# A change to a kernel

A Trainium2 kernel in Tile for eight cores. Each change is traced through the code before it is run; then its result is given, and at the end why.

## The inputs

From the reference program:

~~~python
kernel_name = 'mk_adaln_d1_jaxref_r8_5e3a0b'
~~~

The reference program's inputs, by name, type and shape, before any split over the cores:

~~~text
L0_attn_x: bfloat16 [4, 1024, 128]
L0_attn_W_q: bfloat16 [128, 128]
L0_attn_W_k: bfloat16 [128, 128]
L0_attn_W_v: bfloat16 [128, 128]
L0_attn_W_o: bfloat16 [128, 128]
L0_ffn_sg: bfloat16 [352, 128]
L0_ffn_su: bfloat16 [352, 128]
L0_ffn_sd: bfloat16 [128, 352]
L0_ffn_rg: bfloat16 [7, 352, 128]
L0_ffn_ru: bfloat16 [7, 352, 128]
L0_ffn_rd: bfloat16 [7, 128, 352]
L0_ffn_wr: bfloat16 [7, 128]
L0_ffn_rb: bfloat16 [7]
L0_c: bfloat16 [4, 128]
L0_wmod: bfloat16 [128, 768]
~~~

## The kernel

This version passes the check below.

~~~python
import numpy as np
import ml_dtypes
import concourse.bass as bass
import concourse.tile as tile
from concourse import mybir
BF = mybir.dt.bfloat16
F32 = mybir.dt.float32
I32 = mybir.dt.int32
U32 = mybir.dt.uint32
ALU = mybir.AluOpType
ACT = mybir.ActivationFunctionType
AX = mybir.AxisListType
NT = 22
I_DIM = 352
EPS = 1e-5
def input_shard_spec():
    return {
        "L0_attn_x": (("core_a", "core_b"), None, None),
        "L0_c": (("core_a", "core_b"), None),
    }
def _tables():
    bf = ml_dtypes.bfloat16
    d = 8
    inv = 10000.0 ** (-2.0 * np.arange(4, dtype=np.float64) / d)
    pos = np.arange(1024, dtype=np.float64)
    ang = pos[None, :] * inv[:, None]
    cos = np.cos(ang)
    sin = np.sin(ang)
    ck = np.zeros((128, 1024))
    sk = np.zeros((128, 1024))
    for p in range(128):
        i = (p % 8) // 2
        ck[p] = cos[i]
        sk[p] = -sin[i] if p % 2 == 0 else sin[i]
    ktab = np.concatenate([ck[:, :512], sk[:, :512], ck[:, 512:], sk[:, 512:]], axis=1).astype(bf)
    sc = 1.0 / np.sqrt(8.0)
    qtab = np.zeros((2, 128, 64 + 512 * 2))
    k = np.arange(128)[:, None]
    i = np.arange(64)[None, :]
    for par in range(2):
        qtab[par, :, 0:64] = np.where(k <= 2 * i + par, 0.0, -30000.0)
        for g in range(2):
            sl = slice(512 * g + par, 512 * g + 512, 2)
            qtab[par, :, 64 + 512 * g : 320 + 512 * g] = ck[:, sl] * sc
            qtab[par, :, 320 + 512 * g : 576 + 512 * g] = sk[:, sl] * sc
    qtab = qtab.astype(bf)
    cst = np.zeros((128, 128 + 128 + 16 + 8))
    cst[:, 0:128] = np.eye(128)
    for p in range(128):
        cst[p ^ 1, 128 + p] = 1.0
        cst[p, 256 + p // 8] = 1.0
    cst[:, 272:280] = np.arange(8)[None, :]
    return ktab, qtab, cst.astype(bf)
def kernel(tc, ins, outs):
    nc = tc.nc
    out = outs[0]
    V, S, G, T = nc.vector, nc.scalar, nc.gpsimd, nc.tensor
    ktab_np, qtab_np, cst_np = _tables()
    ktab_d = nc.inline_tensor(ktab_np, name="ktab")
    qtab_d = nc.inline_tensor(qtab_np, name="qtab")
    cst_d = nc.inline_tensor(cst_np, name="cst")
    x_in = ins["L0_attn_x"]
    with (
        tc.sbuf_pool(name="const", bufs=1) as cp,
        tc.sbuf_pool(name="work", bufs=2) as wp,
        tc.sbuf_pool(name="pp", bufs=8) as pp,
        tc.psum_pool(name="acc", bufs=1) as ap,
        tc.psum_pool(name="aux", bufs=1) as xp,
    ):
        NOSYNC = mybir.DependencyInfo(mybir.DependencyClass.NoSync, mybir.DependencyReason.DATA)
        def after(a, b):
            tc.add_manual_dep(a.ins, b.ins.name, NOSYNC, reason="order")
        flip = [0, None]
        def aux(shape, dt=F32, name="aux"):
            flip[0] ^= 1
            if flip[1] is not None and flip[0]:
                return flip[1].tile(shape, dt, tag="ax", name=name)
            return xp.tile(shape, dt, tag="aux", name=name)
        zz = cp.tile([128, 288], BF, name="zz")
        V.memset(zz[:], 0.0)
        parp = T.snap(T.partition_id() % 2)
        hp_cm = tc.psum_pool(name="hp", bufs=6)
        hp = hp_cm.__enter__()
        def head(shape, dt=F32, name="head"):
            return hp.tile(shape, dt, tag="hp", name=name)
        wmt = head([128, 512], name="warm")
        def warm(n):
            for _ in range(n):
                T.matmul(wmt[:, 0:256], zz[:, 0:128], zz[:, 0:256], start=True, stop=True)
        warm(14)
        xt = cp.tile([128, 2, 2, 2, 128], BF, name="xt")
        xv = x_in[0, :, :].rearrange("(f k p j) d -> f k p j d", f=2, k=2, j=2)
        cst = cp.tile([128, 280], BF, name="cst")
        cT = cp.tile([128, 1], BF, name="cT")
        wmod = cp.tile([128, 768], BF, name="wmod")
        wnat = cp.tile([128, 4, 128], BF, name="wnat")
        ktab = cp.tile([128, 2, 2, 512], BF, name="ktab")
        qtab = cp.tile([128, 1088], BF, name="qtab")
        xq = cp.tile([128, 4, 128], BF, name="xq")
        gT = cp.tile([128, 1, NT * 128], BF, name="gT")
        uT = cp.tile([128, 1, NT * 128], BF, name="uT")
        dnat = cp.tile([128, NT * 128], BF, name="dnat")
        dsc = cp.tile([128, NT * 128], BF, name="dsc")
        dT = cp.tile([128, NT, 128], BF, name="dT")
        usp = cp.tile([128, 12, 128], BF, name="usp")
        wr = cp.tile([16, 128], BF, name="wr")
        rb = cp.tile([128, 8], BF, name="rb")
        epst = cp.tile([128, 1], F32, name="epst")
        V.memset(epst[:], EPS)
        V.memset(wr[:], 0.0)
        V.memset(rb[:], -1e30)
        sp = nc.sync
        S.dma_start(out=cT[:], in_=ins["L0_c"][:, :].rearrange("o d -> d o"))
        S.dma_start(out=wmod[:, 0:256], in_=ins["L0_wmod"][:, 0:256])
        S.preload_act_table_set("natural_log_exp_and_others")
        for k in range(2):
            sp.dma_start(out=xt[:, 0, k, :, :], in_=xv[0, k])
        wn = ["L0_attn_W_q", "L0_attn_W_k", "L0_attn_W_v", "L0_attn_W_o"]
        sp.dma_start(out=cst[:], in_=cst_d[:, :])
        sp.dma_start(out=wnat[:, 1, :], in_=ins[wn[1]][:, :])
        for i in (0, 2):
            sp.dma_start(out=wnat[:, i, :], in_=ins[wn[i]][:, :])
        pid = sp.partition_id()
        par = sp.snap(pid % 2)
        ktv = ktab_d[:, :].rearrange("p (f c t) -> p f c t", f=2, c=2)
        sp.dma_start(out=ktab[:, 0, :, :], in_=ktv[:, 0, :, :])
        sp.dma_start(out=qtab[:, 0:576], in_=qtab_d[bass.ds(par, 1), :, 0:576].squeeze(0))
        sp.dma_start(out=wmod[:, 256:768], in_=ins["L0_wmod"][:, 256:768])
        for k in range(2):
            sp.dma_start(out=xt[:, 1, k, :, :], in_=xv[1, k])
        sp.dma_start(out=ktab[:, 1, :, :], in_=ktv[:, 1, :, :])
        sp.dma_start(out=qtab[:, 576:1088], in_=qtab_d[bass.ds(par, 1), :, 576:1088].squeeze(0))
        sp.dma_start(out=wnat[:, 3, :], in_=ins[wn[3]][:, :])
        xqv = x_in[0, :, :].rearrange("(b p two) d -> two p b d", two=2, p=128)
        sp.dma_start(out=xq[:], in_=xqv[bass.ds(par, 1), :, :, :].squeeze(0))
        sp.dma_start(out=wr[0:7, :], in_=ins["L0_ffn_wr"][:, :])
        sp.dma_start(out=rb[:, 0:7], in_=ins["L0_ffn_rb"][:].unsqueeze(0).to_broadcast([128, 7]))
        sp.dma_start(out=dnat[:, 0:352], in_=ins["L0_ffn_sd"][:, :])
        sp.dma_start(
            out=dnat[:, 352:2816].rearrange("h (e i) -> h e i", e=7),
            in_=ins["L0_ffn_rd"][:, :, :].rearrange("e h i -> h e i"),
        )
        for t, s_, r_ in ((gT, "L0_ffn_sg", "L0_ffn_rg"), (uT, "L0_ffn_su", "L0_ffn_ru")):
            sp.dma_start_transpose(out=t[:, :, 0:352], in_=ins[s_][:, :])
            sp.dma_start_transpose(out=t[:, :, 352:2816], in_=ins[r_][:, :, :].rearrange("e i h -> (e i) h"))
        ident = cst[:, 0:128]
        perm = cst[:, 128:256]
        hmask = cst[:, 256:272]
        iota8 = cst[:, 272:280]
        hmf = cp.tile([128, 16], F32, name="hmf")
        G.tensor_copy(hmf[:], hmask)
        maskd = qtab[:, 0:64]
        sg = cp.tile([128, 3], F32, name="sg")
        sc = cp.tile([128, 2], BF, name="sc")
        S.activation(sg[:, 0:1], cT[:], ACT.Exp, scale=-1.0)
        S.activation(sg[:, 1:2], sg[:, 0:1], ACT.Ln, bias=1.0)
        S.activation(sg[:, 2:3], sg[:, 1:2], ACT.Exp, scale=-1.0)
        V.tensor_tensor(sg[:, 0:1], sg[:, 2:3], cT[:], ALU.mult)
        V.tensor_copy(sc[:, 0:1], sg[:, 0:1])
        V.tensor_tensor(sc[:, 1:2], sg[:, 0:1], sc[:, 0:1], ALU.subtract)
        mod = cp.tile([128, 6], F32, name="mod")
        modc = cp.tile([128, 4], F32, name="modc")
        def mod_part(i0, i1):
            pm = aux([128, 512], name="pm")
            for i in range(i0, i1):
                T.matmul(pm[:, 2 * i : 2 * i + 2], wmod[:, i * 128 : i * 128 + 128], sc[:], start=True, stop=True)
            V.tensor_reduce(mod[:, i0:i1], pm[:, 2 * i0 : 2 * i1].rearrange("p (i t) -> p i t", t=2), AX.X, ALU.add)
        mod_part(0, 2)
        V.tensor_scalar(modc[:, 0:1], mod[:, 1:2], 1.0, None, ALU.add)
        pw = ap.tile([128, 5, 128], BF, tag="acc", name="pw")
        wT = cp.tile([128, 5, 128], BF, name="wT")
        for i, (k, m) in enumerate(((1, ident), (1, perm), (0, ident), (0, perm), (2, ident))):
            T.transpose(pw[:, i, :], wnat[:, k, :], m)
        warm(4)
        S.activation(wT[:, 0:2, :], pw[:, 0:2, :], ACT.Copy)
        S.activation(wT[:, 2:5, :], pw[:, 2:5, :], ACT.Copy)
        hT = cp.tile([128, 1024], BF, name="hT")
        kT = cp.tile([128, 1024], BF, name="kT")
        vau = cp.tile([128, 8, 16, 9], BF, name="vau")
        qm = cp.tile([128, 2, 16, 256], BF, name="qm")
        pz4 = [cp.tile([128, 4, 256], BF, name=f"pz4_{i}") for i in range(3)]
        pz16 = [cp.tile([128, 16, 128], BF, name=f"pz16_{i}") for i in range(2)]
        G.memset(vau[:], 1.0)
        for t in pz4 + pz16:
            G.memset(t[:, :, 0:64], 0.0)
        def front(hf):
            st = wp.tile([128, 4, 6], F32, name="st")
            mv = wp.tile([128, 4, 2], F32, name="mv")
            rs = wp.tile([128, 4], F32, name="rs")
            rr = wp.tile([128, 4], F32, name="rr")
            mr = wp.tile([128, 1], F32, name="mr")
            xh = wp.tile([128, 4, 128], BF, name="xh")
            xf = xt[:, hf, :, :, :].rearrange("p k j d -> p (k j) d")
            for k in range(4):
                V.bn_stats(st[:, k, :], xf[:, k, :])
            for k in range(4):
                V.bn_aggr(mv[:, k, :], st[:, k, :])
            S.activation(rr[:], mv[:, :, 1], ACT.Ln, bias=epst[:, 0:1])
            S.activation(rs[:], rr[:], ACT.Exp, scale=-0.5)
            if hf == 0:
                pts = [head([128, 2, 128], BF, name="pt")[:] for _ in range(2)]
                V.scalar_tensor_tensor(mr[:], mv[:, 3, 0:1], -1.0, rs[:, 3:4], ALU.mult, ALU.mult)
                S.activation(xh[:, 3, :], xf[:, 3, :], ACT.Identity, scale=rs[:, 3:4], bias=mr[:])
            else:
                ptb = aux([128, 4, 128], BF, name="pt")
                pts = [ptb[:, 0:2, :], ptb[:, 2:4, :]]
            for k in range(4):
                if hf or k < 3:
                    V.tensor_scalar(xh[:, k, :], xf[:, k, :], mv[:, k, 0:1], rs[:, k : k + 1], ALU.subtract, ALU.mult)
                T.transpose(pts[k // 2][:, k % 2, :], xh[:, k, :], ident)
            if hf == 0:
                warm(5)
            h0 = hf * 512
            for k in range(2):
                dst = hT[:, h0 + k * 256 : h0 + k * 256 + 256].rearrange("p (t j) -> p j t", j=2)
                if hf == 0 and k == 1:
                    S.activation(dst, pts[k], ACT.Identity, scale=modc[:, 0:1], bias=mod[:, 0:1])
                else:
                    V.tensor_scalar(dst, pts[k], modc[:, 0:1], mod[:, 0:1], ALU.mult, ALU.add)
            yield
            def pair(wi, rhs, tc_, ts_, dst, names, late=False):
                if hf == 0 and not late:
                    pa_ = head([128, 256], name="pk")[:]
                    pb_ = head([128, 256], name="pk")[:]
                else:
                    pb = aux([128, 2, 256], name="pk")
                    pa_, pb_ = pb[:, 0, :], pb[:, 1, :]
                T.matmul(pa_, wT[:, wi, :], rhs, start=True, stop=True)
                T.matmul(pb_, wT[:, wi + 1, :], rhs, start=True, stop=True)
                if hf == 0 and not late:
                    warm(5)
                t1 = wp.tile([128, 256], BF, name=names + "1")
                t2 = wp.tile([128, 256], BF, name=names + "2")
                a_ = V.tensor_tensor(t1[:], pa_, tc_, ALU.mult)
                if hf == 0 and not late:
                    S.activation(t2[:], pb_, ACT.Copy)
                    V.tensor_tensor(t2[:], t2[:], ts_, ALU.mult)
                else:
                    V.tensor_tensor(t2[:], pb_, ts_, ALU.mult)
                V.tensor_tensor(dst, t1[:], t2[:], ALU.add)
                return a_
            def kpart(k):
                c = h0 + k * 256
                tb = ktab[:, hf, :, k * 256 : k * 256 + 256]
                return pair(0, hT[:, c : c + 256], tb[:, 0, :], tb[:, 1, :], kT[:, c : c + 256], "k", late=(k == 1))
            q3 = wp.tile([128, 256], BF, name="q3")
            def qpart():
                o = 64 + 512 * hf
                return pair(2, hT[:, bass.ds(parp + h0, 256, step=2)], qtab[:, o : o + 256], qtab[:, o + 256 : o + 512], q3[:], "q")
            def mask(h):
                if hf == 0 and h == 3:
                    return S.activation(qm[:, hf, h, :], q3[:], ACT.Copy, scale=hmf[:, 3:4])
                return V.tensor_scalar(qm[:, hf, h, :], q3[:], hmask[:, h : h + 1], None, ALU.mult)
            def vpart():
                pv = aux([128, 4, 128], name="pv")
                for k in range(4):
                    T.matmul(pv[:, k, :], hT[:, h0 + k * 128 : h0 + k * 128 + 128], wT[:, 4, :], start=True, stop=True)
                dst = vau[:, hf * 4 : hf * 4 + 4, :, 0:8]
                src = pv[:].rearrange("p k (h d) -> p k h d", d=8)
                if hf == 0:
                    S.activation(dst, src, ACT.Copy)
                else:
                    V.tensor_copy(dst, src)
            if hf == 0:
                kpart(0)
                qpart()
                ms = [mask(h) for h in range(4)]
                vpart()
                for h in range(4, 16):
                    mask(h)
                after(kpart(1), ms[2])
            else:
                qpart()
                yield
                for h0_ in range(0, 16, 4):
                    for h in range(h0_, h0_ + 4):
                        mask(h)
                    yield
                kpart(0)
                yield
                vpart()
                yield
                kpart(1)
                yield
        cnt = {"z4": 0, "z16": 0}
        last_exp = [None]
        last_sc = [None]
        def attention(g, hooks={}):
            q0 = g * 256
            acc = ap.tile([128, 512], F32, tag="acc", name="acc")
            jobs = []
            for kt in (0, 2, 3, 1) if g == 0 else range(8):
                w = 256 - max(0, 64 * kt - q0)
                nh = 2 * (512 // w)
                for h0 in range(0, 16, nh):
                    jobs.append((kt, h0, nh, w))
            def score(job):
                kt, h0, nh, w = job
                nb = nh // 2
                scp = big([128, 2, 512], name="scp")
                diag = 64 * kt >= g * 256
                bias = []
                for a in range(2 if diag else 0):
                    bias.append(T.matmul(
                        scp[:, a, 0 : nb * w].rearrange("p (b c) -> p b c", b=nb)[:, :, 0:64],
                        ident,
                        maskd.unsqueeze(1).to_broadcast([128, nb, 64]),
                        start=True, stop=False, skip_group_check=True,
                    ))
                for i in range(nh):
                    last_sc[0] = T.matmul(
                        scp[:, i // nb, (i % nb) * w : (i % nb) * w + w],
                        kT[:, kt * 128 : kt * 128 + 128],
                        qm[:, g, h0 + i, 256 - w : 256],
                        start=not diag, stop=True, skip_group_check=diag,
                    )
                    if diag:
                        after(last_sc[0], bias[i // nb])
                return scp
            nxt = score(jobs[0])
            z0 = T.matmul(acc[:, 0:288], zz[:, 0:128], zz[:, 0:288], start=True, stop=True)
            after(z0, last_sc[0])
            for ji, (kt, h0, nh, w) in enumerate(jobs):
                scp = nxt
                nb = nh // 2
                c0 = 256 - w
                odd = c0 % 128 == 64
                pad = 64 if odd else 0
                if odd:
                    if nh == 4:
                        P = pz4[cnt["z4"] % 3]
                        cnt["z4"] += 1
                    else:
                        P = pz16[cnt["z16"] % 2]
                        cnt["z16"] += 1
                else:
                    P = pp.tile([128, nh, w], BF, tag="P", name="P")
                last_exp[0] = S.activation(
                    P[:, :, pad : pad + w].rearrange("p (a b) c -> p a b c", a=2),
                    scp[:, :, 0 : nb * w].rearrange("p a (b c) -> p a b c", b=nb),
                    ACT.Exp,
                )
                if ji + 1 < len(jobs):
                    nxt = score(jobs[ji + 1])
                for h in hooks.get(ji, ()):
                    h()
                cb = c0 - pad
                for i in range(nh):
                    for b in range(2):
                        if 128 * b < cb:
                            continue
                        a0 = b * 144 + (h0 + i) * 9
                        mm = T.matmul(
                            acc[:, a0 : a0 + 9],
                            P[:, i, 128 * b - cb : 128 * b - cb + 128],
                            vau[:, kt, h0 + i, :],
                            start=False, stop=False, skip_group_check=True,
                        )
                        after(mm, z0)
            return acc
        NEWTON = 1.0 / 16.0
        wrT = cp.tile([128, 8], F32, name="wrT")
        woT = cp.tile([128, 1, 128], BF, name="woT")
        identf = cp.tile([128, 128], F32, name="identf")
        def late_mod():
            mod_part(2, 6)
            G.tensor_copy(identf[:], ident)
            G.tensor_scalar(modc[:, 1:2], mod[:, 4:5], 1.0, NEWTON, ALU.add, ALU.mult)
            gs = cp.tile([128, 2], F32, name="gs")
            gg = cp.tile([128, 2], F32, name="gg")
            gv = mod[:].rearrange("p (a b) -> p a b", b=3)[:, :, 2]
            G.tensor_scalar(gs[:], gv, 0.0, 2.0, ALU.is_ge, ALU.mult)
            G.tensor_scalar(gs[:], gs[:], -1.0, None, ALU.add)
            G.tensor_tensor(gg[:], gs[:], gv, ALU.mult)
            G.tensor_scalar(gg[:], gg[:], 0.25, None, ALU.max)
            G.tensor_tensor(modc[:, 2:4], gg[:], gs[:], ALU.mult)
            wos = cp.tile([128, 128], BF, name="wos")
            V.tensor_scalar(wos[:], wnat[:, 3, :], modc[:, 2:3], None, ALU.mult)
            V.tensor_scalar(dsc[:], dnat[:], modc[:, 3:4], None, ALU.mult)
            sp.dma_start_transpose(out=woT[:], in_=wos[:])
            wrb = cp.tile([128, 1, 16], BF, name="wrb")
            sp.dma_start_transpose(out=wrb[:], in_=wr[:])
            sp.dma_start_transpose(out=dT[:], in_=dsc[:])
            G.tensor_copy(wrT[:], wrb[:, 0, 0:8])
            G.memset(usp[:], 0.0)
            for i, (t, o) in enumerate(((2, 96), (5, 64), (8, 32), (13, 96), (16, 64), (19, 32))):
                G.tensor_copy(usp[:, 2 * i, 0:o], uT[:, 0, t * 128 : t * 128 + o])
                G.tensor_copy(usp[:, 2 * i + 1, o:128], uT[:, 0, t * 128 + o : t * 128 + 128])
        res = {}
        def chain(g, acc, b0, nb):
            bs = range(nb)
            av = acc[:, b0 * 144 : (b0 + nb) * 144].rearrange("p (b h e) -> p b h e", b=nb, e=9)
            rec = wp.tile([128, nb, 16], F32, name="rec")
            V.reciprocal(rec[:], av[:, :, :, 8])
            o = wp.tile([128, nb, 16, 8], BF, name="o")
            V.tensor_tensor(o[:], av[:, :, :, 0:8], rec[:].unsqueeze(3).to_broadcast([128, nb, 16, 8]), ALU.mult)
            yield
            po = aux([128, nb, 128], BF, name="po")
            for b in bs:
                T.transpose(po[:, b, :], o[:, b, :, :].rearrange("p h d -> p (h d)"), ident)
            oT = wp.tile([128, nb, 128], BF, name="oT")
            V.tensor_copy(oT[:], po[:])
            pa = aux([128, nb, 128], name="pa")
            for b in bs:
                T.matmul(pa[:, b, :], oT[:, b, :], woT[:, 0, :], start=True, stop=True)
            x1 = wp.tile([128, nb, 128], F32, name="x1", bufs=3)
            V.tensor_tensor(x1[:], pa[:], xq[:, 2 * g + b0 : 2 * g + b0 + nb, :], ALU.add)
            st = wp.tile([128, nb, 6], F32, name="st2")
            mv = wp.tile([128, nb, 2], F32, name="mv2")
            ve = wp.tile([128, nb], F32, name="ve2")
            for b in bs:
                V.bn_stats(st[:, b, :], x1[:, b, :])
            for b in bs:
                V.bn_aggr(mv[:, b, :], st[:, b, :])
            V.tensor_scalar_add(ve[:], mv[:, :, 1], EPS)
            y = wp.tile([128, nb], F32, name="ry")
            t = wp.tile([128, nb], F32, name="rt")
            yi = wp.tile([128, nb], I32, name="ryi")
            V.tensor_scalar(yi[:], ve[:].bitcast(I32), 1, None, ALU.logical_shift_right)
            V.tensor_scalar(y[:].bitcast(I32), yi[:], -1.0, float(0x5F3759DF), ALU.mult, ALU.add)
            for cc in (-3.0, -12.0):
                for b in bs:
                    V.scalar_tensor_tensor(t[:, b : b + 1], y[:, b : b + 1], ve[:, b : b + 1], y[:, b : b + 1], ALU.mult, ALU.mult)
                V.scalar_tensor_tensor(y[:], t[:], cc, y[:], ALU.add, ALU.mult)
            xh = wp.tile([128, nb, 128], F32, name="xh2")
            p2 = aux([128, nb, 128], F32, name="p2")
            for b in bs:
                V.tensor_scalar(xh[:, b, :], x1[:, b, :], mv[:, b, 0:1], y[:, b : b + 1], ALU.subtract, ALU.mult)
                T.transpose(p2[:, b, :], xh[:, b, :], identf[:])
            h2 = wp.tile([128, nb, 128], BF, name="h2", bufs=3)
            h2f = wp.tile([128, nb, 128], F32, name="h2f")
            V.tensor_scalar(h2[:], p2[:], modc[:, 1:2], mod[:, 3:4], ALU.mult, ALU.add)
            if g == 0:
                V.tensor_scalar(h2f[:], p2[:], modc[:, 1:2], mod[:, 3:4], ALU.mult, ALU.add)
            else:
                S.activation(h2f[:], p2[:], ACT.Identity, scale=modc[:, 1:2], bias=mod[:, 3:4])
            pl = aux([128, nb, 8], name="pl")
            for b in bs:
                T.matmul(pl[:, b, :], h2f[:, b, :], wrT[:], start=True, stop=True)
            lg = wp.tile([128, nb, 8], F32, name="lg")
            V.tensor_tensor(lg[:], pl[:], rb[:].unsqueeze(1).to_broadcast([128, nb, 8]), ALU.add)
            m8 = wp.tile([128, nb, 8], F32, name="m8")
            i8 = wp.tile([128, nb, 8], U32, name="i8")
            for b in bs:
                V.max(m8[:, b, :], lg[:, b, :])
            dl = wp.tile([128, nb], F32, name="dl")
            V.tensor_tensor(dl[:], m8[:, :, 0], m8[:, :, 1], ALU.subtract)
            for b in bs:
                V.max_index(i8[:, b, :], m8[:, b, :], lg[:, b, :])
            idf = wp.tile([128, nb, 2], F32, name="idf")
            V.tensor_copy(idf[:], i8[:, :, 0:2])
            th = wp.tile([128, nb], F32, name="th")
            ws = wp.tile([128, nb, 2], F32, name="ws")
            if g == 0:
                S.activation(th[:], dl[:], ACT.Exp, scale=-1.0)
                V.tensor_scalar_add(dl[:], th[:], 1.0)
                V.reciprocal(ws[:, :, 0], dl[:])
                V.tensor_tensor(ws[:, :, 1], ws[:, :, 0], th[:], ALU.mult)
            else:
                a_ = S.activation(th[:], dl[:], ACT.Tanh, scale=0.5)
                after(a_, last_exp[0])
                V.tensor_scalar(ws[:, :, 0], th[:], 0.5, 0.5, ALU.mult, ALU.add)
                V.tensor_scalar(ws[:, :, 1], th[:], -0.5, 0.5, ALU.mult, ALU.add)
            wa = wp.tile([128, nb, 8], F32, name="wa")
            wb = wp.tile([128, nb, 8], F32, name="wb")
            wt = wp.tile([128, nb, 8], BF, name="wt")
            for b in bs:
                V.tensor_scalar(wa[:, b, :], iota8, idf[:, b, 0:1], ws[:, b, 0:1], ALU.is_equal, ALU.mult)
                V.tensor_scalar(wb[:, b, :], iota8, idf[:, b, 1:2], ws[:, b, 1:2], ALU.is_equal, ALU.mult)
            V.tensor_tensor(wt[:], wa[:], wb[:], ALU.add)
            h2w = wp.tile([128, 7, nb * 128], BF, name="h2w", bufs=3)
            step_e = 4 // nb
            for e0 in range(0, 7, step_e):
                ne = min(step_e, 7 - e0)
                pb = aux([128, step_e, nb, 128], name="pb")
                for e in range(ne):
                    for b in bs:
                        T.matmul(pb[:, e, b, :], wt[:, b, e0 + e : e0 + e + 1].to_broadcast([128, 128]), ident, start=True, stop=True)
                V.tensor_tensor(
                    h2w[:, e0 : e0 + ne, :],
                    pb[:, 0:ne, :, :].rearrange("p e b t -> p e (b t)"),
                    h2[:].rearrange("p b t -> p (b t)").unsqueeze(1).to_broadcast([128, ne, nb * 128]),
                    ALU.mult,
                )
            for b in bs:
                res[2 * g + b0 + b] = (x1[:, b, :], h2[:, b, :], h2w[:, :, b * 128 : b * 128 + 128])
            yield
        straddle = {t: i for i, t in enumerate((2, 5, 8, 13, 16, 19))}
        def ffn(u):
            x1, h2, h2w = res[u]
            b = u % 2
            y = wp.tile([128, 128], BF, name="y")
            acc = ap.tile([128, 512], F32, tag="acc", name="dn") if b else dp.tile([128, 512], F32, tag="dn", name="dn")
            prev = None
            def up(dst, t):
                e = t * 128 // I_DIM
                ps = [(e, uT[:, 0, t * 128 : t * 128 + 128])]
                if t in straddle:
                    i = straddle[t]
                    ps = [(e, usp[:, 2 * i, :]), (e + 1, usp[:, 2 * i + 1, :])]
                p = None
                for k, (e, w_) in enumerate(ps):
                    r = h2 if e == 0 else h2w[:, e - 1, :]
                    mm = T.matmul(dst, w_, r, start=(k == 0), stop=(k == len(ps) - 1))
                    if p is not None:
                        after(mm, p)
                    p = mm
            for ci, t0 in enumerate(range(0, NT, 4)):
                n = min(4, NT - t0)
                pg = fp.tile([128, 4, 128], F32, tag="f", name="pg")
                pu = fp.tile([128, 4, 128], F32, tag="f", name="pu")
                for i in range(n):
                    t = t0 + i
                    T.matmul(pg[:, i, :], gT[:, 0, t * 128 : t * 128 + 128], h2, start=True, stop=True)
                for i in range(n):
                    up(pu[:, i, :], t0 + i)
                sl = wp.tile([128, 4, 128], BF, name="sl", bufs=4)
                a_ = S.activation(sl[:, 0:n, :], pg[:, 0:n, :], ACT.Silu)
                after(a_, last_exp[0])
                hm = wp.tile([128, 4, 128], BF, name="hm", bufs=4)
                if u < 2 or ci % 3 == 1:
                    ub = wp.tile([128, 4, 128], BF, name="ub", bufs=3)
                    a_ = S.activation(ub[:, 0:n, :], pu[:, 0:n, :], ACT.Copy)
                    after(a_, last_exp[0])
                    V.tensor_tensor(hm[:, 0:n, :], ub[:, 0:n, :], sl[:, 0:n, :], ALU.mult)
                else:
                    V.tensor_tensor(hm[:, 0:n, :], pu[:, 0:n, :], sl[:, 0:n, :], ALU.mult)
                for i in range(n):
                    t = t0 + i
                    mm = T.matmul(acc[:, 0:128], hm[:, i, :], dT[:, t, :], start=(t == 0), stop=(t == NT - 1))
                    if prev is not None:
                        after(mm, prev)
                    prev = mm
            V.tensor_tensor(y[:], acc[:, 0:128], x1, ALU.add)
            return y
        every = [cp.tile([128, 8, 128], BF, name=f"every{i}") for i in range(4)]
        ov = out[:, :, :].rearrange("b (q p two) d -> q p b two d", q=4, p=128, two=2)
        def send(q, y):
            with tc.collective(replica_groups=[list(range(8))], shared_outs=[every[q][:]], sems=1) as cc:
                (recv,) = cc.sems
                cc.remote_dma_broadcast_einops(every[q][:], y[:], remote_sem=recv, repeat="R p d -> S p R d")
                cc.wait_inc(recv, 16, acquire=[every[q][:]])
            nc.sync.dma_start(out=ov[q], in_=every[q][:].rearrange("p (b two) d -> p b two d", two=2))
        for _ in front(0):
            pass
        f1 = front(1)
        def step():
            next(f1, None)
        hp_cm.__exit__(None, None, None)
        sc_pool_cm = tc.psum_pool(name="scp", bufs=3, reuse_waits="tile")
        bp = sc_pool_cm.__enter__()
        def big(shape, dt=F32, name="big"):
            return bp.tile(shape, dt, tag="big", name=name)
        accB = attention(0, {0: [step], 4: [step], 7: [step]})
        step()
        chB = chain(0, accB, 0, 2)
        next(chB)
        def rest():
            late_mod()
            for _ in chB:
                pass
        accA = attention(1, {0: [step], 1: [step], 2: [step], 4: [step], 6: [step], 8: [step, rest]})
        sc_pool_cm.__exit__(None, None, None)
        fp_cm = tc.psum_pool(name="fp", bufs=4, reuse_waits="tile")
        fp = fp_cm.__enter__()
        dp_cm = tc.psum_pool(name="dn", bufs=1, reuse_waits="tile")
        ax_cm = tc.psum_pool(name="ax", bufs=1, reuse_waits="tile")
        ax = ax_cm.__enter__()
        dp = dp_cm.__enter__()
        flip[1] = ax
        for b in range(2):
            for _ in chain(1, accA, b, 1):
                pass
        for u in range(4):
            send(u, ffn(u))
        dp_cm.__exit__(None, None, None)
        ax_cm.__exit__(None, None, None)
        fp_cm.__exit__(None, None, None)
~~~

## The check

Each version is built for the chip and then run in the instruction-level simulator with its race detector on. The run must end, and the outputs must be finite and agree with the reference within bounds. A version can fail by a data race, a semaphore race, a deadlock, NaN or inf, wrong values, a read of memory that it has not written, or a refusal by the build. The simulator fills memory that was never written with NaN and refuses most reads of bytes that still belong to an earlier tile. Tile gives a tile its slot at its first write; tiles of one tag take their slots in the order in which the code first writes them, while other ready work may be reordered; a deadlock over slots is found when the kernel is built.

## Change 1, to the kernel above

~~~diff
--- before.py
+++ after.py
@@ -291,12 +291,11 @@
             jobs = []
             for kt in (0, 2, 3, 1) if g == 0 else range(8):
                 w = 256 - max(0, 64 * kt - q0)
-                nh = 2 * (512 // w)
-                for h0 in range(0, 16, nh):
-                    jobs.append((kt, h0, nh, w))
+                nb = 512 // w
+                for h0 in range(0, 8, nb):
+                    jobs.append((kt, h0, nb, w))
             def score(job):
-                kt, h0, nh, w = job
-                nb = nh // 2
+                kt, h0, nb, w = job
                 scp = big([128, 2, 512], name="scp")
                 diag = 64 * kt >= g * 256
                 bias = []
@@ -307,22 +306,24 @@
                         maskd.unsqueeze(1).to_broadcast([128, nb, 64]),
                         start=True, stop=False, skip_group_check=True,
                     ))
-                for i in range(nh):
-                    last_sc[0] = T.matmul(
-                        scp[:, i // nb, (i % nb) * w : (i % nb) * w + w],
-                        kT[:, kt * 128 : kt * 128 + 128],
-                        qm[:, g, h0 + i, 256 - w : 256],
-                        start=not diag, stop=True, skip_group_check=diag,
-                    )
-                    if diag:
-                        after(last_sc[0], bias[i // nb])
+                for i in range(nb):
+                    for a in range(2):
+                        r = slice(64 * a, 64 * a + 64)
+                        last_sc[0] = T.matmul(
+                            scp[:, a, i * w : i * w + w],
+                            kT[r, kt * 128 : kt * 128 + 128],
+                            qm[r, g, a * 8 + h0 + i, 256 - w : 256],
+                            start=not diag, stop=True, skip_group_check=diag,
+                        )
+                        if diag:
+                            after(last_sc[0], bias[a])
                 return scp
             nxt = score(jobs[0])
             z0 = T.matmul(acc[:, 0:288], zz[:, 0:128], zz[:, 0:288], start=True, stop=True)
             after(z0, last_sc[0])
-            for ji, (kt, h0, nh, w) in enumerate(jobs):
+            for ji, (kt, h0, nb, w) in enumerate(jobs):
                 scp = nxt
-                nb = nh // 2
+                nh = 2 * nb
                 c0 = 256 - w
                 odd = c0 % 128 == 64
                 pad = 64 if odd else 0
@@ -349,11 +350,12 @@
                     for b in range(2):
                         if 128 * b < cb:
                             continue
-                        a0 = b * 144 + (h0 + i) * 9
+                        hd = (i // nb) * 8 + h0 + i % nb
+                        a0 = b * 144 + hd * 9
                         mm = T.matmul(
                             acc[:, a0 : a0 + 9],
                             P[:, i, 128 * b - cb : 128 * b - cb + 128],
-                            vau[:, kt, h0 + i, :],
+                            vau[:, kt, hd, :],
                             start=False, stop=False, skip_group_check=True,
                         )
                         after(mm, z0)
~~~

### Trace

1. The diff hunk by hunk.
 - Job list: the job tuple now holds `nb` per bank. The head loop is `range(0, 8, nb)` instead of `range(0, 16, nh)`.
 - `score`: the bias matmuls stay. The score matmuls now run over `i` and `a` on partition slices `r = slice(64 * a, 64 * a + 64)` of `kT` and `qm`, with head `a * 8 + h0 + i`. They write bank `a` of `scp` at column `i * w`.
 - Consumer loop: `nh = 2 * nb` is derived, and the rest of the exp code keeps its names.
 - PV loop: `hd = (i // nb) * 8 + h0 + i % nb` picks the `acc` columns and the `vau` head.
 - No pool, tag, semaphore or tile size changes.

2. Job counts. The hooks are keyed on the job index, so the counts matter.
 - For g=0 the order is kt=0 (w=256, nb=2), kt=2 (w=128, nb=4), kt=3 (w=64, nb=8), kt=1 (w=192, nb=2).
 - `range(0, 8, nb)` gives 4, 2, 1 and 4 jobs, 11 in all. The old `range(0, 16, 2*nb)` gave the same 4, 2, 1 and 4.
 - For g=1, kt=0 to 4 have w=256 and 4 jobs each, kt=5 has w=192 and 4 jobs, kt=6 has 2, kt=7 has 1.
 - Hook indices 0, 4, 7 and 0, 1, 2, 4, 6, 8 all exist. The counts agree.

3. Is contracting 64 rows enough for a head?
 - `qm[:, hf, h, :]` is `q3` times `hmask[:, h]`, and `cst[p, 256 + p // 8] = 1.0` makes that mask nonzero only at partitions 8h to 8h+7.
 - Heads 0–7 lie in rows 0–63 and heads 8–15 in rows 64–127. Slice `r` for `a` covers heads `a*8` to `a*8+7`, and the dropped rows contribute zeros.
 - The arithmetic holds.

4. Are the operands legal? `kT[r, ...]` and `qm[r, ...]` start at partition 0 or 64 with 64 rows, both operands at the same start. The Trainium skill's TensorE page lets the row position follow the operands' start partitions, at 0, 32, 64 or 96. The output still starts at PSUM partition 0 with 128 rows and at most 256 columns, so this is legal.

5. Do two row tiles meet in one bank? The Trainium skill's PSUM page says different row tiles must not write one bank at the same time.
 - `scp` is `[128, 2, 512]` F32, so each `a` is exactly one 2 KiB bank.
 - `scp[:, a, i * w : i * w + w]` sends row tile 0 only to bank 0 and row tile 64 only to bank 1.
 - The full-height bias matmul uses all row groups, so it shares row groups with each score tile that follows it. It is not a disjoint row tile beside them.
 - A slot's next use comes after the exp has read it. No conflict is found.

6. Do the written-bits still work?
 - On a diagonal job, `bias[a]` starts bank `a` with `start=True` on 64 columns of each head. The scores follow with `start=False`, accumulating there and overwriting the other columns.
 - `after(last_sc[0], bias[a])` names the bias of the same bank. Each bank has one starting matmul, so interleaving `a` does not clear another group's bits.
 - Off the diagonal every matmul is complete on its own.
 - `z0` is ordered after `last_sc[0]`, still the last matmul of the first job.

7. Does the PV index match the exp layout?
 - The exp writes `P` as `(a b)` with a=2, so P index i is bank `i // nb`, place `i % nb`.
 - With nb=2 and h0=2: i=0 gives head 2, i=1 head 3, i=2 head 10, i=3 head 11. The score put heads 2 and 3 in bank 0 and 10 and 11 in bank 1.
 - With nb=8, `hd` runs 0 to 15. The mapping is consistent for `acc` and `vau` alike.

8. Which heads must exist when each job is scored? The order within a group changed from heads 0–3, 4–7, 8–11, 12–15 to {0,1,8,9}, {2,3,10,11}, {4,5,12,13}, {6,7,14,15}. Are the masks written before the first read?
 - For g=0, `for _ in front(0): pass` emits all sixteen masks before `attention(0, ...)`. That half closes.

9. For g=1 the masks come from the generator `f1`, stepped by hooks. By hand:
 - `attention(0, {0: [step], 4: [step], 7: [step]})` advances it three times. The first step ends at the `yield` after `hT`, the second after `qpart()`, and the third after masks 0–3.
 - The bare `step()` afterwards emits masks 4–7 and stops at its `yield`.
 - `chain(0, accB, 0, 2)` and `next(chB)` do not touch `f1`.
 - At entry to `attention(1, ...)`, `qm[:, 1, 0:8, :]` is written and `qm[:, 1, 8:16, :]` is not.

10. The first trip of attention(1): `nxt = score(jobs[0])` stands before the job loop, hence before any hook.
 - Job 0 is (kt=0, h0=0, nb=2, w=256). With a=1, i=0 it reads `qm[64:128, 1, 8, 0:256]`, and with i=1 head 9.
 - Their writers, `mask(8)` to `mask(11)`, are emitted by the `step` in hook 0, which runs after `score(jobs[1])` as well. Job 1 therefore reads heads 10 and 11 too early also.
 - Job 2 is scored at ji=1, after hook 0 only. It reads heads 12 and 13, whose masks come with hook 1, later on the same trip.
 - Job 3, scored at ji=2, finds everything written.
 - In the old order, job 0 needed 0–3, job 1 needed 4–7, job 2 needed 8–11 just after hook 0, and job 3 needed 12–15 after hook 1. That schedule fitted exactly.

11. Could anything else have filled those bytes? `qm` is `cp.tile([128, 2, 16, 256], BF, name="qm")` in the `bufs=1` const pool. It has no memset: the memsets cover `vau`, `pz4`, `pz16`, `usp` and small tiles. Only `mask` writes `qm`.
 - Could Tile move the masks ahead? Dependencies follow traced order, so the later `mask(8)` is a write after the read and waits for the matmul. The order is fixed the wrong way round, with no race.
 - The tile already owns its slot through earlier writes, so no slot deadlock arises.

12. Weighing. Row tiling, banks, written-bits, counts and head mapping close. The changed head order makes the first two or three jobs of the second group read `qm` head blocks 8–13 before their masks are traced, on every schedule. Those bytes were never written and hold the NaN fill, so the matmul's read is the first fault. NaN in `scp`, `P` and `acc` would be its consequence. The forecast is a failure by reading unwritten memory, with NaN as the nearest alternative label.

Verdict before the run: it reads memory that it has not written, or goes out of bounds (chance of passing: 3 in 100).

### Result

The version read memory that it had not written, or went out of bounds.

~~~text
concourse.bass_interp.WorkerFailure: Worker process crashed during simulation: 1 (exit code 1), 2 (exit code 1), 3 (exit code 1), 4 (exit code 1), 5 (exit code 1), 6 (exit code 1), 7 (exit code 1), 8 (exit code 1)
Worker 1 raised RuntimeError: Attempt to read data for sbuf tensor qm_212 (id: 33) accessed memory that's uninitialized
(The other workers' errors are in this exception's `raised`, and on stderr.)
~~~

## Trying a fix

Step 10 found this fault. The message's `qm_212` is the `qm` tile, whose `qm[64:128, 1, 8, 0:256]` job 0 reads before `mask(8)` is traced. A repair must emit `front(1)`'s masks in the new pairing, which keeps the hooks and the row tiling.

~~~diff
--- before.py
+++ after.py
@@ -273,6 +273,6 @@
                 qpart()
                 yield
-                for h0_ in range(0, 16, 4):
-                    for h in range(h0_, h0_ + 4):
+                for h0_ in range(0, 8, 2):
+                    for h in (h0_, h0_ + 1, h0_ + 8, h0_ + 9):
                         mask(h)
                     yield
~~~

Four yields of four masks remain, so every hook count holds. Heads 0, 1, 8, 9 and 2, 3, 10, 11 exist before `attention(1, ...)`; 4, 5, 12, 13 come with hook 0, just before job 2's heads are needed by `score`, and 6, 7, 14, 15 with hook 1. Tiles and pools are unchanged. The remaining risk is a fault of the 64-row matmuls that the stopped run hid; it seems small. Chance of passing: 88 in 100.

The patched version passed the check.

The pass confirms that the fault was the mismatch between group 1's mask order and the new order of its jobs; the patched version was not run on a chip. The patch cures it, adds no order and gives up no part of the change. The cause's "must emit `front(1)`'s masks in the new pairing" is too strong: two more `step()` calls before `attention(1, ...)` would also write heads 8–15 first (not run), at the price of tracing those masks earlier.

## Why change 1 failed

The rule is the check's: no read of unwritten memory. That the reads precede the masks comes from the code. Before the change, the ascending head blocks of the jobs matched the ascending mask blocks of `front(1)`, each traced before the score that read it, so `qm` needed no memset. A chip would be harmed too: those scores would use whatever SBUF held (not run).

The trace in hindsight. Step 10 decided it, on step 9's count of four generator steps; both hold. Step 12's "first two or three jobs" is loose beside step 10, which already gives three. The job counts 4, 2, 1, 4 (11 in all) and the head sets recount correctly. No second fault was named apart from the NaN that would follow, and the patched run showed none. The first run's stop left steps 5 to 7 open; the patched version keeps the row slices, banks and `hd` mapping and passed the check. No step rested on left-out lines.

To carry over. When a change reorders which blocks each reader takes, list them and compare them with the writes traced by then. Here that means the heads of each score against the generator steps, counting the score issued before the loop and the one issued ahead of each hook.
